# A change to a kernel

A Trainium2 kernel in raw Bass. Each change is traced through the code before it is run; then its result is given, and at the end why.

## The inputs

From the reference program:

~~~python
kernel_name = 'mk_decoder_postln_d1_seqx_r8_4dee4f'
~~~

The reference program's inputs, by name, type and shape:

~~~text
x: float32 [16, 56, 128]
ctx_768: float32 [16, 1500, 96]
L0_attn_in_proj_w: float32 [128, 288]
L0_attn_conv_w: float32 [4, 1, 288]
L0_attn_conv_b: float32 [288]
L0_attn_theta: float32 [1, 1, 32, 4, 4]
L0_attn_decay_slopes: float32 [28]
L0_attn_anchor_slopes: float32 [4]
L0_attn_score_scale: float32 [32]
L0_attn_deriv_logits: float32 [3]
L0_attn_norm_scale: float32 [32]
L0_attn_W_re: float32 [16, 4]
L0_attn_W_im: float32 [16, 4]
L0_attn_out_proj_w: float32 [128, 128]
L0_xattn_Wq: float32 [128, 128]
L0_xattn_bq: float32 [128]
L0_xattn_Wk: float32 [96, 128]
L0_xattn_bk: float32 [128]
L0_xattn_Wv: float32 [96, 128]
L0_xattn_bv: float32 [128]
L0_ffn_Wr: float32 [8, 128]
L0_ffn_br: float32 [8]
L0_ffn_W1: float32 [8, 512, 128]
L0_ffn_b1: float32 [8, 512]
L0_ffn_W2: float32 [8, 128, 512]
L0_ffn_b2: float32 [8, 128]
L0_ffn_gamma: float32 [128]
L0_ffn_beta: float32 [128]
~~~

## The kernel

This version passes the check below. Parts that the changes do not touch are left out, as marked.

~~~python
from contextlib import ExitStack
from math import log, pi, sqrt
import numpy as np
import concourse.bass as bass
from concourse import mybir
ALU = mybir.AluOpType
ACT = mybir.ActivationFunctionType
AX = mybir.AxisListType
F32 = mybir.dt.float32
F16 = mybir.dt.float16
U32 = mybir.dt.uint32
B, L, D = 16, 56, 128
K, H, M = 32, 4, 4
TAPS = 4
SK, DC = 1500, 96
E, F = 8, 512
T = B * L
HALVES = 2
HB = B // HALVES
HW = HB * L
PAIRS = B // 2
PT = 2 * L
PPH = PAIRS // HALVES
GAP = 64
GT = GAP + L
KP, KC = 125, 12
SN = 500
SB = SK // SN
FC = F // 128
HT = 128
WS = 16.0
MAGIC = 1.5 * 2.0 ** 23
LN_EPS = 1e-5
V_DOWN = 20
FIRST = [("w_in", 3 * D), ("conv_b", 3), ("theta", M), ("slope", 1), ("dist", L), ("score_scale", 1), ("deriv", 3)]
SMALL = [("norm_scale", 2 * M), ("w_ri", 2 * M * H), ("group_mask", D), ("ident", D), ("w_out", D), ("w_q", D), ("b_q", 1),
         ("w_k", DC + 1), ("w_v", D), ("w_r", E), ("b_r", E), ("gamma", D), ("beta", D), ("b_1", E * FC),
         ("b_2", D), ("iota", E)]
def places(names):
    at, n = {}, 0
    for name, width in names:
        at[name] = (n, n + width)
        n += width
    return at, n
class Own:
    def __init__(self, eng, sem):
        self.eng, self.sem, self.base, self.n = eng, sem, 0, 0
    def turn(self, base):
        self.base, self.n = base, 0
    def mark(self, ins):
        ins.then_inc(self.sem, 1)
        self.n += 1
        return self.base + self.n
    def need(self, value):
        self.eng.wait_ge(self.sem, value)
def decoder_kernel(nc, x_T, x_tok, ctx, ctx_T, first, conv_w, small, w_1, w_2, out):
    with ExitStack() as stack:
        def sb(name, shape, dt=F32):
            return stack.enter_context(nc.sbuf_tensor(name, shape, dt))
        def sem(name):
            return stack.enter_context(nc.semaphore(name))
        bank = stack.enter_context(nc.psum_tensor("bank", [128, 8, 512], F32))
# ... lines 63 to 66 left out
        convw_sb = sb("convw_sb", [128, 3, TAPS, D])
        def par(name, rows=128):
            a, b = at1[name] if name in at1 else at2[name]
            return (first_sb if name in at1 else small_sb)[0:rows, a:b]
# ... lines 71 to 75 left out
        reset = sb("reset", [128, M * HW])
# ... lines 77 to 95 left out
        sc = sb("sc", [128, HALVES, HW])
        gate = sb("gate", [128, HALVES, HW])
        ph_0 = sb("ph_0", [128, M, HW])
        pc_0 = sb("pc_0", [128, M, HW])
# ... lines 100 to 103 left out
        sums = sb("sums", [128, work])
        squares = sb("squares", [128, 2 * M * HW])
        y_gated = sb("y_gated", [128, HALVES, HW])
        poly = [sb("poly_0", [128, HW])[:], y_gated[:, 1, :]]
        ctx_slot = sb("ctx_slot", [KP, 2, 2, KC, DC])
# ... lines 109 to 121 left out
        rstd = sb("rstd", [PT, PAIRS])
        exp_sb = [squares[0:GT, s * SK:(s + 1) * SK] for s in range(2)]
        expT_sb = ph_0[0:KP].rearrange("p m w -> p (m w)")[:, 0:KC * GT].rearrange("p (c q) -> p c q", c=KC)
        w_raw = sb("w_raw", [128, 2, 2, F])
# ... lines 126 to 147 left out
        s_cw = [sem(f"conv_weights_loaded_{g}") for g in range(3)]
        s_xT = [sem(f"x_transposed_loaded_{c}") for c in range(HALVES)]
        s_par = sem("small_params_loaded")
        s_xtok = sem("x_tokens_loaded")
# ... lines 152 to 154 left out
        s_cst = sem("constants_set")
        s_ones = sem("context_ones_set")
        s_convw = sem("conv_folded")
        s_z = sem("z_done")
        s_xv = sem("values_read")
        s_sc = sem("scores_read")
        s_warm = sem("ones_for_warming")
        s_score = sem("score_clipped")
        s_p = sem("score_exp")
        s_sp = sem("small_act")
        s_sd = sem("small_dve")
        s_gate = sem("gate_read")
        s_phase = sem("phase_reduced")
        s_cos = sem("cosines_done")
        s_sin = sem("sines_done")
        s_turns = sem("whole_turns_done")
        s_poly = sem("weighted_polynomial_done")
        s_im = sem("sin_terms_done")
        s_re = sem("re_sums_done")
        s_ims = sem("im_sums_done")
        s_sq = sem("squares_done")
        s_blk = sem("group_weights_ready")
        s_y = sem("y_done")
        s_ss = sem("square_sums_done")
        s_v = sem("variance_ready")
        s_f = sem("factor_ready")
        s_yg = sem("y_gated_ready")
        s_o = sem("mix_out_done")
        s_var = sem("mix_variance_ready")
        s_rstd = sem("mix_rstd_ready")
        s_x1 = sem("x1_ready")
        s_x1t = sem("x1_turned")
        s_x1T = sem("x1T_ready")
        own_v, own_a, own_g = sem("vector_own"), sem("scalar_own"), sem("gpsimd_own")
        loop_v, loop_a, loop_g = sem("vector_attend_own"), sem("scalar_attend_own"), sem("gpsimd_attend_own")
        a_q, a_qsb, a_qk, a_qksb = sem("q_done"), sem("q_read"), sem("qk_done"), sem("qk_read")
        a_s, a_max, a_exp, a_t = sem("scores_done"), sem("max_done"), sem("weights_done"), sem("weights_turned")
        a_et, a_pv, a_u = sem("turned_read"), sem("context_sum_done"), sem("context_sum_read")
        a_ut, a_utsb, a_r = sem("context_sum_turned"), sem("context_sum_turned_read"), sem("values_done")
        a_vr, a_rden = sem("values_read_off_psum"), sem("inverse_sum_ready")
        a_res, a_rstd, a_x2 = sem("attended_stats_ready"), sem("attend_rstd_ready"), sem("x2_ready")
        a_x2t, a_x2T, a_x2s = sem("x2_turned"), sem("x2T_ready"), sem("x2_split")
        m_wl = sem("expert_weights_split")
# ... lines 198 to 211 left out
        VALUE, GATE, SCORE = range(3)
        Z_ORDER = [(0, VALUE), (0, SCORE), (1, VALUE), (1, SCORE), (0, GATE), (1, GATE)]
        Z = {cg: n for n, cg in enumerate(Z_ORDER)}
        Y_BANK, SS_BANK, O_BANK, T_BANK = (6, 4), (7, 5), (3, 6), (6, 6)
        def part(e, n):
            return (n % FC, n // FC) if isinstance(e, int) and e in (0, E - 1) else (n // HALVES, n % HALVES)
        LAST_BANK = (6, 7, 0, 1)
        C_EPS, C_HALFPI, C_FACTOR, C_ONE = range(4)
# ... lines 220 to 222 left out
            def taps(g):
                sp_.dma_start(convw_sb[:, g].rearrange("p k n -> p (k n)"),
                              conv_w[g * TAPS * D:(g + 1) * TAPS * D].partition_broadcast(128)).then_inc(s_cw[g], 16)
            taps(VALUE)
            def tokens(c):
                sp_.dma_start(xpad[:, c * HB:(c + 1) * HB], x_T[:, c * HB:(c + 1) * HB]).then_inc(s_xT[c], 16)
# ... lines 229 to 234 left out
            def ctx_pair(i, s):
                for j in range(2):
                    sp_.dma_start(ctxT_slot[0:DC, s, j, :], ctx_T[2 * i + j]).then_inc(s_ctxT[s], 16)
            def ctx_rows(i, s):
                for j in range(2):
                    sp_.dma_start(ctx_slot[:, s, j],
                                  ctx[2 * i + j]).then_inc(s_ctx[s], 16)
            def load_w(which, e, s):
                src = (w_1, w_2)[which][e]
                sp_.dma_start(w_raw[:, s, which, :], src).then_inc(s_w[2 * which + s], 16)
# ... lines 245 to 250 left out
            def next_ctx(i, s):
                sp_.wait_ge(a_s, i + 2)
                ctx_pair(i + 3, 1 - s)
                sp_.wait_ge(a_pv, i + 1)
                ctx_rows(i + 2, s)
# ... lines 256 to 273 left out
        def _(pe):
            def keep_warm(n, to=O_BANK[0]):
                for _ in range(n):
                    mm = pe.matmul(bank[:, to, 0:HW // 2], reset[:, 0:D], reset[:, 0:HW // 2], start=True,
                                   stop=True)
                return mm
            pe.wait_ge(s_warm, 1)
            keep_warm(4).then_inc(s_warm, 1)
            for c, g in Z_ORDER:
                if g == VALUE:
                    pe.wait_ge(s_xT[c], 16)
                pe.wait_ge(s_convw, (VALUE, SCORE, GATE).index(g) + 1)
                for k in range(TAPS):
                    mm = pe.matmul(bank[:, Z[c, g], 0:HW], w_conv[:, g, k, :],
                                   xpad[:, HB * c:HB * (c + 1), k:k + L], start=(k == 0), stop=(k == TAPS - 1))
                mm.then_inc(s_z, 1)
            def group_sums(c, n):
                pe.wait_ge(s_blk, 1)
                if c and n == 0:
                    pe.wait_ge(s_gate, 2)
                for j in range(n * M, n * M + M):
                    if j % 2 == 0:
                        pe.wait_ge((s_re, s_ims)[n], 2 * c + (j % M) // 2 + 1)
                    mm = pe.matmul(bank[:, Y_BANK[c], 0:HW], w_blk[:, j, :], sums[:, j * HW:(j + 1) * HW],
                                   start=(j == 0), stop=(j == 2 * M - 1))
                mm.then_inc(s_y, 1)
            def group_squares(c, first, last):
                for j in range(first, last):
                    if j % M == 0:
                        pe.wait_ge(s_sq, 2 * c + 1 + j // M)
                    mm = pe.matmul(bank[:, SS_BANK[c], 0:HW], par("group_mask"), squares[:, j * HW:(j + 1) * HW],
                                   start=(j == 0), stop=(j == 2 * M - 1))
                if last == 2 * M:
                    mm.then_inc(s_ss, 1)
            def project_out(c):
                pe.wait_ge(s_yg, c + 1)
                for j in range(PPH):
                    mm = pe.matmul(bank[0:PT, O_BANK[c], j * D:(j + 1) * D], y_gated[:, c, j * PT:(j + 1) * PT],
                                   par("w_out"), start=True, stop=True)
                mm.then_inc(s_o, 1)
            def turn_x1(c):
                pe.wait_ge(s_x1, c + 1)
                for j in range(PPH):
                    mm = pe.transpose(bank[:, T_BANK[c], j * PT:(j + 1) * PT], x1[:, c * PPH + j, :],
                                      ident[0:PT, 0:PT])
                mm.then_inc(s_x1t, 1)
            group_sums(0, 0)
            group_squares(0, 0, M)
            group_sums(0, 1)
            group_squares(0, M, 2 * M)
            group_sums(1, 0)
            group_sums(1, 1)
            project_out(0)
            def query(i):
                pe.matmul(bank[:, 7, 0:PT], par("w_q"), x1T[:, bass.ds(i * PT, PT)],
                          start=True, stop=True).then_inc(a_q, 1)
            def query_keys(i):
                pe.wait_ge(a_qsb, i + 1)
                pe.matmul(bank[0:DC + 1, 7, 128:128 + PT], par("w_k"), q_sb[:], start=True, stop=True).then_inc(a_qk, 1)
            def scores(i, s, turn):
                pe.wait_ge(a_qksb, i + 1)
                pe.wait_ge(s_ctxT[s], turn)
                for j, rows in ((0, GAP), (1, L)):
                    for n in range(SB):
                        mm = pe.matmul(bank[j * GAP:j * GAP + rows, n, 0:SN], qk_sb[:, j * L:j * L + rows],
                                       ctxT_slot[:, s, j, n * SN:(n + 1) * SN], start=True, stop=True)
                mm.then_inc(a_s, 1)
            def turn_weights(s, third):
                for c in range(4 * third, 4 * third + 4):
                    mm = pe.transpose(bank[0:KP, 3 + third, (c % 4) * GT:(c % 4 + 1) * GT],
                                      exp_sb[s][:, c * KP:(c + 1) * KP], ident[0:GT, 0:GT])
                mm.then_inc(a_t, 1)
            def context_sum(i, s, turn):
                pe.wait_ge(a_et, 3 * i + 3)
                pe.wait_ge(s_ctx[s], turn)
                for j, rows in ((0, GAP), (1, L)):
                    for c in range(KC):
                        mm = pe.matmul(bank[j * GAP:j * GAP + rows, 6, 0:DC],
                                       expT_sb[:, c, j * GAP:j * GAP + rows], ctx_slot[:, s, j, c, :],
                                       start=(c == 0), stop=(c == KC - 1))
                mm.then_inc(a_pv, 1)
            def turn_sum(i):
                pe.wait_ge(a_u, i + 1)
                pe.transpose(bank[0:DC + 1, 7, 256:256 + GT], u_sb[:], ident[0:GT, 0:GT]).then_inc(a_ut, 1)
            def values(i):
                pe.wait_ge(a_utsb, i + 1)
                pe.matmul(bank[0:PT, 6, 128:128 + D], uT_sb[:], par("w_v", DC + 1), start=True,
                          stop=True).then_inc(a_r, 1)
            def turn_x2(i):
                pe.wait_ge(a_x2, i + 1)
                pe.transpose(bank[:, 7, 384:384 + PT], x2_now[:], ident[0:PT, 0:PT]).then_inc(a_x2t, 1)
            def attend_turn(i, s, ctxT_next, ctx_last, stage=2, more=True, last=False):
                pe.wait_ge(a_exp, i + 1)
                if not last:
                    scores(i + 1, 1 - s, ctxT_next)
                if stage == 1:
# ... lines 370 to 372 left out
                        pe.wait_ge(a_x2T, i - 1)
                    query(i + 2)
                if stage:
                    if stage == 1:
                        pe.wait_ge(s_x1T, 2)
                    if stage == 2:
                        pe.wait_ge(a_vr, i - 1)
                    context_sum(i - 1, 1 - s, ctx_last)
                if more:
                    query_keys(i + 2)
                turn_weights(s, 0)
                turn_weights(s, 1)
                if stage:
                    if more:
                        pe.wait_ge(a_qksb, i + 3)
                    turn_sum(i - 1)
                turn_weights(s, 2)
                if stage:
                    values(i - 1)
                if stage == 2:
                    turn_x2(i - 2)
            group_squares(1, 0, M + 1)
            turn_x1(0)
            group_squares(1, M + 1, M + 2)
            pe.wait_ge(s_x1T, 1)
            query(0)
            group_squares(1, M + 2, M + 3)
            query_keys(0)
            group_squares(1, M + 3, 2 * M)
            pe.wait_ge(s_ones, 1)
            scores(0, 0, 32)
            query(1)
            project_out(1)
            query_keys(1)
            pe.wait_ge(a_qksb, 2)
            keep_warm(3)
            attend_turn(0, 0, 32, None, stage=0)
            pe.wait_ge(a_qksb, 3)
            attend_turn(1, 1, 64, 32, stage=1)
            with pe.Fori(1, PAIRS // 2 - 1) as t:
                attend_turn(2 * t, 0, 32 * t + 32, 32 * t)
                attend_turn(2 * t + 1, 1, 32 * t + 64, 32 * t + 32)
            attend_turn(PAIRS - 2, 0, 16 * PAIRS, 16 * PAIRS - 32, more=False)
            attend_turn(PAIRS - 1, 1, None, 16 * PAIRS, more=False, last=True)
            def hidden(e, s, n):
                f, c = part(e, n)
                for k, (w, x) in enumerate(((w1h, x2h), (w1h, x2l), (w1l, x2h))):
                    mm = pe.matmul(bank[:, n % 4, 0:HW], w[:, s, f * 128:(f + 1) * 128],
                                   x[:, c * HW:(c + 1) * HW], start=(k == 0), stop=(k == 2))
                mm.then_inc(m_l1, 1)
            def outs(e, s, n, last=False):
                half = n // 2
                if n == 0:
                    pe.wait_ge(m_wl, 2 * e + 2)
                if last and n % 2 == 0:
                    pe.wait_ge(m_hl, 8 * e + 4 + 4 * half)
                elif n == 0:
                    pe.wait_ge(m_hl, 8 * e + 8)
                if last and n < 2:
                    pe.wait_ge(m_acc, 2 * e + 1 + n)
                elif not last and n % 2 == 0:
                    pe.wait_ge(m_acc, 2 * e + 1 + half)
                for i in (2 * n, 2 * n + 1):
                    to, j = (LAST_BANK[n], i % 2) if last else (4 + 2 * s + half, i % PPH)
                    for f in range(FC):
                        for k, (h_, w_) in enumerate(((hh, w2h), (hh, w2l), (hl, w2h))):
                            mm = pe.matmul(bank[:, to, j * D:(j + 1) * D], h_[:, s, f, i, :],
                                           w_[:, s, f, :], start=(f == 0 and k == 0), stop=(f == FC - 1 and k == 2))
                if last:
                    mm.then_inc(m_last, 1)
                elif n % 2:
                    mm.then_inc(m_l2, 1)
            def logits(i):
                return pe.matmul(bank[0:PT, 4, i * E:(i + 1) * E], x2T[:, i * PT:(i + 1) * PT], par("w_r"),
                                 start=True, stop=True)
            pe.wait_ge(m_wl, 1)
# ... lines 449 to 455 left out
            hidden(0, 0, 2)
            keep_warm(2, 5)
            pe.wait_ge(a_x2T, PAIRS)
            turn_sum(PAIRS - 1)
            hidden(0, 0, 3)
            values(PAIRS - 1)
            for i in range(PAIRS - 1):
                logits(i)
            keep_warm(2, 5)
            turn_x2(PAIRS - 1)
            keep_warm(1, 5)
            pe.wait_ge(a_x2T, PAIRS + 1)
            logits(PAIRS - 1).then_inc(m_log, 1)
            keep_warm(2, 5)
            pe.wait_ge(a_x2s, 2 * PAIRS)
            for n in range(4, 8):
# ... lines 472 to 474 left out
            for i in range(PAIRS):
                mm = pe.transpose(bank[0:E, 4 + i // PPH, (i % PPH) * PT:(i % PPH + 1) * PT], rw[:, i, :],
                                  ident[0:PT, 0:PT])
            mm.then_inc(m_rt, 1)
            keep_warm(3, 7)
            pe.wait_ge(m_rwT, 1)
            for i in range(PAIRS):
                mm = pe.matmul(bank[0:PT, 6 + i // PPH, (i % PPH) * D:(i % PPH + 1) * D],
                               rwT[:, i * PT:(i + 1) * PT], par("b_2", E), start=True, stop=True)
            mm.then_inc(m_l2, 2)
            def two_hidden(e, s, n):
                for k in (2 * n, 2 * n + 1):
                    pe.wait_ge(m_relu, 8 * e + k - 3)
                    hidden(e, s, k)
            def expert_turn(e, s):
                pe.wait_ge(m_wl, 2 * e + 3)
                for n in range(4):
                    two_hidden(e + 1, 1 - s, n)
                    outs(e, s, n)
# ... lines 494 to 511 left out
        def _(act):
# ... lines 513 to 520 left out
            act.wait_ge(s_sd, 2)
            nc.scalar.activation(time_w[:], par("dist"), ACT.Exp, scale=sp[:, 3:4]).then_inc(s_sp, 1)
            act.wait_ge(s_in, 16)
            def read_values(c):
                act.wait_ge(s_z, Z[c, VALUE] + 1)
                nc.scalar.activation(xv[:, c, :], bank[:, Z[c, VALUE], 0:HW], ACT.Identity,
                                     bias=par("conv_b")[:, 0:1]).then_inc(s_xv, 1)
            def read_scores(c):
                act.wait_ge(s_z, Z[c, SCORE] + 1)
                act.wait_ge(s_sd, 3)
                nc.scalar.activation(sc[:, c, :], bank[:, Z[c, SCORE], 0:HW], ACT.Identity, bias=sbias[:],
                                     scale=par("score_scale")).then_inc(s_sc, 1)
            def exponentials(c):
                act.wait_ge(s_score, c + 1)
                nc.scalar.activation(sc[:, c, :], sc[:, c, :], ACT.Exp).then_inc(s_p, 1)
            def read_gates(c):
                act.wait_ge(s_z, Z[c, GATE] + 1)
                gr = own.mark(nc.scalar.activation(xg[:, c, :], bank[:, Z[c, GATE], 0:HW], ACT.Identity,
                                                   bias=par("conv_b")[:, 1:2]))
                own.need(gr)
                nc.scalar.activation(gate[:, c, :], xg[:, c, :], ACT.Tanh, scale=0.5).then_inc(s_gate, 1)
            def cosines(c):
                for k in range(2):
                    m = slice(2 * k, 2 * k + 2)
                    act.wait_ge(s_phase, 2 * c + k + 1)
                    a = own.mark(nc.scalar.activation(pc[c][:, m, :], ph[c][:, m, :], ACT.Abs))
                    own.need(a)
                    nc.scalar.activation(pc[c][:, m, :], pc[c][:, m, :], ACT.Sin, scale=-1.0,
                                         bias=cst[:, C_HALFPI:C_HALFPI + 1]).then_inc(s_cos, 1)
            def sines(c):
                for k in range(2):
                    m = slice(2 * k, 2 * k + 2)
                    nc.scalar.activation(ph[c][:, m, :], ph[c][:, m, :], ACT.Sin).then_inc(s_sin, 1)
            def square(c, n):
                act.wait_ge((s_re, s_ims)[n], 2 * c + 2)
                if c:
                    act.wait_ge(s_ss, c)
                w = slice(n * M * HW, (n + 1) * M * HW)
                nc.scalar.activation(squares[:, w], sums[:, w], ACT.Square).then_inc(s_sq, 1)
            def factor(c):
                act.wait_ge(s_v, c + 1)
                a = own.mark(nc.scalar.activation(sc[:, c, :], sc[:, c, :], ACT.Ln, scale=2.0 ** -V_DOWN))
                own.need(a)
                nc.scalar.activation(sc[:, c, :], sc[:, c, :], ACT.Exp, scale=-0.5,
                                     bias=cst[:, C_FACTOR:C_FACTOR + 1]).then_inc(s_f, 1)
            def inv_std(own_, var, tmp, to, done):
                a = own_.mark(nc.scalar.activation(tmp, var, ACT.Ln, bias=cst[0:PT, C_EPS:C_EPS + 1]))
                own_.need(a)
                nc.scalar.activation(to, tmp, ACT.Exp, scale=-0.5).then_inc(done, 1)
            def mix_inv_std(c):
                w = slice(c * PPH, (c + 1) * PPH)
                act.wait_ge(s_var, c + 1)
                inv_std(own, mv[:, w, 1], lnv[:, w], rstd[:, w], s_rstd)
            def x1T_copy(c):
                act.wait_ge(s_x1t, c + 1)
                nc.scalar.copy(x1T[:, c * HW:(c + 1) * HW], bank[:, T_BANK[c], 0:HW]).then_inc(s_x1T, 1)
            read_values(0)
            read_scores(0)
            read_values(1)
            exponentials(0)
            act.preload_act_table_set("trig_and_small")
            cosines(0)
            sines(0)
            read_scores(1)
            cosines(1)
            sines(1)
            act.preload_act_table_set("exp_and_others")
            exponentials(1)
            square(0, 0)
            square(0, 1)
            read_gates(0)
            read_gates(1)
            act.preload_act_table_set("natural_log_exp_and_others")
            square(1, 0)
            factor(0)
            square(1, 1)
            mix_inv_std(0)
            x1T_copy(0)
            loop = Own(act, loop_a)
            def queries(i):
                act.wait_ge(a_q, i + 1)
                nc.scalar.activation(q_sb[:], bank[:, 7, 0:PT], ACT.Identity, bias=qbias[:],
                                     scale=1.0 / sqrt(D)).then_inc(a_qsb, 1)
            def weights_exp(i, s):
                act.wait_ge(a_max, i + 1)
                nc.scalar.activation(exp_sb[s].rearrange("q (n k) -> q n k", n=SB), bank[0:GT, 0:SB, 0:SN], ACT.Exp,
                                     bias=neg_max[0:GT, :], accum_out=den[:, s:s + 1]).then_inc(a_exp, 1)
            def turned_sum(i):
                act.wait_ge(a_ut, i + 1)
                nc.scalar.copy(uT_sb[:].rearrange("d (j l) -> d j l", j=2),
                               bank[0:DC + 1, 7, 256:256 + 2 * GAP].rearrange("d (j l) -> d j l", j=2)[:, :, 0:L]
                               ).then_inc(a_utsb, 1)
            def attended_inv_std(i):
                act.wait_ge(a_res, i + 1)
                inv_std(loop, mv[:, 0, 1:2], lnv[:, 0:1], rstd[:, 0:1], a_rstd)
            def attend_turn(i, s, first=False, second=False, more=True, last=False):
                if second:
                    x1T_copy(1)
                if more:
                    queries(i + 2)
                if not last:
                    weights_exp(i + 1, 1 - s)
                act.wait_ge(a_t, 3 * i + 1)
# ... lines 624 to 629 left out
            queries(0)
            factor(1)
            queries(1)
            weights_exp(0, 0)
# ... lines 634 to 641 left out
            attend_turn(PAIRS - 2, 0, more=False)
            attend_turn(PAIRS - 1, 1, more=False, last=True)
            def relu(e, s, n):
                f, c = part(e, n)
                if n == 0:
                    act.wait_ge(m_b1, e + 1)
                act.wait_ge(m_l1, 8 * e + n + 1)
                nc.scalar.activation(hh[:, s, f, c * PPH:(c + 1) * PPH, 0:PT], bank[:, n % 4, 0:HW]
                                     .rearrange("p (j t) -> p j t", j=PPH), ACT.Relu, scale=1.0 / WS,
                                     bias=b1_now[:, s, f:f + 1])
            def relu_again(e, s, n, wait=True):
                f, c = part(e, n)
                if wait:
                    act.wait_ge(m_hl, 8 * e + n - 3)
                nc.scalar.activation(hid[:, n % 4, :], bank[:, n % 4, 0:HW], ACT.Relu, scale=1.0 / WS,
                                     bias=b1_now[:, s, f:f + 1]).then_inc(m_relu, 1)
            def b1_copy(e, s):
                a = at2["b_1"][0]
                nc.scalar.copy(b1_now[:, s, :], small_sb[:, bass.ds(a + FC * e, FC)]).then_inc(m_b1, 1)
            def first_relu(n):
                relu(0, 0, n)
                relu_again(0, 0, n, wait=n > 3)
# ... lines 664 to 674 left out
            def expert_turn(e, s):
                b1_copy(e, s)
                for n in range(2 * FC):
                    if n == 0:
                        act.wait_ge(m_l2, 2 * e)
                    relu(e, s, n)
                    relu_again(e, s, n)
# ... lines 682 to 685 left out
            def final_inv_std(q, second):
                w = slice(2 * q, 2 * q + 2)
                act.wait_ge(f_var, 2 * q + 1 + second)
                inv_std(own, mv[:, w, 1], lnv[:, w], rstd2[:, w] if second else rstd[:, w], f_rstd)
            def final_norm(q):
                act.wait_ge(f_bias, q + 1)
                for j in (2 * q, 2 * q + 1):
                    ins = nc.scalar.activation(x1[:, j, :], acc[:, j, :], ACT.Identity, bias=nmr[:, j:j + 1],
                                               scale=rstd2[:, j:j + 1])
                ins.then_inc(f_out, 1)
# ... lines 696 to 701 left out
        def _(dve):
            own = Own(dve, own_v)
            V = nc.vector
# ... lines 705 to 710 left out
            V.memset(cst[:, C_ONE:C_ONE + 1], 1.0).then_inc(s_cst, 1)
            def fold(g):
                dve.wait_ge(s_cw[g], 16)
                V.tensor_tensor(w_conv[:, g], par("w_in")[:, g * D:(g + 1) * D].unsqueeze(1)
                                .broadcast_to([128, TAPS, D]), convw_sb[:, g], ALU.mult).then_inc(s_convw, 1)
# ... lines 716 to 719 left out
            own.need(a)
            V.tensor_scalar(dsm[:, 0:3], par("deriv"), dsm[:, 3:4], None, ALU.subtract).then_inc(s_sd, 1)
            own.mark(V.tensor_scalar(theta_t[:], par("theta"), 1.0 / (2 * pi), None, ALU.mult))
            dve.wait_ge(s_sp, 3)
            a = own.mark(V.scalar_tensor_tensor(sp[:, 3:4], par("slope"), 0.0, sp[:, 2:3], ALU.max, ALU.add))
            own.need(a)
            V.tensor_scalar(sp[:, 3:4], sp[:, 3:4], -1.0, None, ALU.mult).then_inc(s_sd, 1)
            V.tensor_tensor(sbias[:], par("conv_b")[:, 2:3], par("score_scale"), ALU.mult).then_inc(s_sd, 1)
            a = own.mark(V.tensor_reduce(dsm[:, 7:8], dsm[:, 4:7], AX.X, ALU.add))
            own.need(a)
# ... lines 730 to 733 left out
            a = own.mark(V.tensor_scalar(dsm[:, 11:12], dsm[:, 10:11], -1.0, None, ALU.mult))
            fold(SCORE)
            fold(GATE)
            own.need(1)
            dve.wait_ge(s_warm, 2)
            own.mark(V.memset(reset[:].rearrange("p (n l) -> p n l", l=L)[:, :, 0:1], 0.0))
            dve.wait_ge(s_par, 16)
            V.tensor_scalar(qbias[:], par("b_q"), 1.0 / sqrt(D), None, ALU.mult).then_inc(s_sd, 1)
            a = own.mark(V.tensor_tensor(w_rin[:], par("w_ri").rearrange("p (j h) -> p j h", j=2 * M),
                                         par("norm_scale").unsqueeze(2).broadcast_to([128, 2 * M, H]), ALU.mult))
            own.need(a)
            for j in range(2 * M):
                ins = V.tensor_tensor(w_blk[:, j, :].rearrange("p (k h) -> p k h", k=K),
                                      w_rin[:, j, :].unsqueeze(1).broadcast_to([128, K, H]),
                                      par("group_mask").rearrange("p (k h) -> p k h", k=K), ALU.mult)
            ins.then_inc(s_blk, 1)
            W = M * HW
            def clip(c):
                dve.wait_ge(s_sc, c + 1)
                V.tensor_scalar(sc[:, c, :], sc[:, c, :], 20.0, -20.0, ALU.min, ALU.max).then_inc(s_score, 1)
            def gates(c):
                dve.wait_ge(s_gate, c + 1)
                own.mark(V.scalar_tensor_tensor(gate[:, c, :], gate[:, c, :], 1.0, xg[:, c, :], ALU.add, ALU.mult))
            def weights(c):
                pw = terms[:, 2 * W:2 * W + HW]
                q0 = poly[c]
                a = own.mark(V.tensor_scalar(q0, xv[:, c, :], dsm[:, 11:12], dsm[:, 9:10], ALU.mult, ALU.add))
                own.need(a)
                a = own.mark(V.tensor_tensor(q0, q0, xv[:, c, :], ALU.mult))
                dve.wait_ge(s_p, c + 1)
                dve.wait_ge(s_sp, 4)
                b = own.mark(V.tensor_tensor(pw.rearrange("p (b l) -> p b l", b=HB),
                                             sc[:, c, :].rearrange("p (b l) -> p b l", b=HB),
                                             time_w[:].unsqueeze(1).broadcast_to([128, HB, L]), ALU.mult))
                own.need(b)
                V.scalar_tensor_tensor(q0, q0, dsm[:, 8:9], pw, ALU.add, ALU.mult).then_inc(s_poly, 1)
            def phases(c, k, between=None):
                part_ = ph[c][:, 2 * k:2 * k + 2, :]
                if c == 0:
                    if k == 0:
                        dve.wait_ge(s_xv, 1)
                    for m in (2 * k, 2 * k + 1):
                        a = own.mark(V.tensor_scalar(ph[c][:, m, :], xv[:, c, :], theta_t[:, m:m + 1], MAGIC,
                                                     ALU.mult, ALU.add))
                    own.need(a)
                    a = own.mark(V.tensor_scalar(part_, part_, -MAGIC, 2 * pi, ALU.add, ALU.mult))
                    own.need(a)
                for m in (2 * k, 2 * k + 1):
                    a = own.mark(V.scalar_tensor_tensor(ph[c][:, m, :], xv[:, c, :], par("theta")[:, m:m + 1],
                                                        ph[c][:, m, :], ALU.mult, ALU.subtract))
                if between:
                    between()
                own.need(a)
                V.tensor_scalar(part_, part_, 3.1415925, -3.1415925, ALU.min, ALU.max).then_inc(s_phase, 1)
            W2 = 2 * HW
            def cos_terms(c, k):
                dve.wait_ge(s_cos, 2 * c + k + 1)
                dve.wait_ge(s_poly, c + 1)
                return own.mark(V.tensor_tensor(terms[:, k * W2:(k + 1) * W2].rearrange("p (m w) -> p m w", m=2),
                                                pc[c][:, 2 * k:2 * k + 2, :],
                                                poly[c].unsqueeze(1).broadcast_to([128, 2, HW]), ALU.mult))
            def scan(at, k):
                w = slice(at + k * W2, at + (k + 1) * W2)
                return V.tensor_tensor_scan(sums[:, w], reset[:, 0:W2], terms[:, w], 0.0, ALU.mult, ALU.add)
            def scan_re(c, terms_ready):
                for k in range(2):
                    own.need(terms_ready[k])
                    if c and k == 0:
                        dve.wait_ge(s_y, 2 * c - 1)
                        dve.wait_ge(s_sq, 2 * c - 1)
                    scan(0, k).then_inc(s_re, 1)
                return own.mark(V.tensor_tensor_scan(sums[:, 2 * W:2 * W + HW], reset[:, 0:HW],
                                                     terms[:, 2 * W:2 * W + HW], 0.0, ALU.mult, ALU.add))
            def scan_im(c):
                for k in range(2):
                    dve.wait_ge(s_im, 2 * c + k + 1)
                    if c and k == 0:
                        dve.wait_ge(s_y, 2 * c)
                        dve.wait_ge(s_sq, 2 * c)
                    scan(W, k).then_inc(s_ims, 1)
            def denominator(c, weights_summed):
                own.need(weights_summed)
                a = own.mark(V.tensor_scalar(sc[:, c, :], sums[:, 2 * W:2 * W + HW], 1e-4, sqrt(LN_EPS),
                                             ALU.max, ALU.mult))
                own.need(a)
                return own.mark(V.tensor_tensor(sc[:, c, :], sc[:, c, :], sc[:, c, :], ALU.mult))
            def split(which, e, s, turn, own_):
                raw = w_raw[:, s, which, :]
                high, low = ((w1h[:, s, :], w1l[:, s, :]),
                             (w2h[:, s].rearrange("p f d -> p (f d)"), w2l[:, s].rearrange("p f d -> p (f d)")))[which]
                dve.wait_ge(s_w[2 * which + s], turn)
                a = own_.mark(V.tensor_scalar(high, raw, WS, None, ALU.mult))
                own_.need(a)
                V.scalar_tensor_tensor(low, raw, WS, high, ALU.mult, ALU.subtract).then_inc(m_wl, 1)
            def variance(c):
                dve.wait_ge(s_ss, c + 1)
                own.need(dens[c])
                V.scalar_tensor_tensor(sc[:, c, :], bank[:, SS_BANK[c], 0:HW], 1.0 / (2 * H * M), sc[:, c, :],
                                       ALU.mult, ALU.add).then_inc(s_v, 1)
            def gated(c):
                dve.wait_ge(s_f, c + 1)
                a = own.mark(V.tensor_tensor(gate[:, c, :], gate[:, c, :], sc[:, c, :], ALU.mult))
                own.need(a)
                V.tensor_tensor(y_gated[:, c, :], bank[:, Y_BANK[c], 0:HW], gate[:, c, :], ALU.mult).then_inc(s_yg, 1)
            def mixed(c):
                w = slice(c * PPH, (c + 1) * PPH)
                dve.wait_ge(s_o, c + 1)
                a = own.mark(V.tensor_tensor(x1[:, w, :], bank[0:PT, O_BANK[c], 0:PPH * D]
                                             .rearrange("p (j d) -> p j d", j=PPH), xtok[:, w, :], ALU.add))
                own.need(a)
                for j in range(c * PPH, (c + 1) * PPH):
                    a = own.mark(V.bn_stats(stat[:, j, :], x1[:, j, :]))
                own.need(a)
                for j in range(c * PPH, (c + 1) * PPH):
                    ins = V.bn_aggr(mv[:, j, :], stat[:, j, :])
                ins.then_inc(s_var, 1)
            def mixed_norm(c):
                dve.wait_ge(s_rstd, c + 1)
                for j in range(c * PPH, (c + 1) * PPH):
                    ins = V.tensor_scalar(x1[:, j, :], x1[:, j, :], mv[:, j, 0:1], rstd[:, j:j + 1],
                                          ALU.subtract, ALU.mult)
                ins.then_inc(s_x1, 1)
            phases(0, 0, between=lambda: clip(0))
            phases(0, 1)
            weights(0)
            terms_ready = [cos_terms(0, 0)]
            dve.wait_ge(s_turns, 1)
            phases(1, 0)
            terms_ready.append(cos_terms(0, 1))
            phases(1, 1)
            b = scan_re(0, terms_ready)
            clip(1)
            scan_im(0)
            dens = [denominator(0, b)]
            weights(1)
            b = scan_re(1, [cos_terms(1, 0), cos_terms(1, 1)])
            variance(0)
            gates(0)
            scan_im(1)
            dens.append(denominator(1, b))
            gated(0)
            gates(1)
            split(0, 0, 0, 16, own)
            dve.wait_ge(s_xtok, 16)
            mixed(0)
            mixed_norm(0)
            V.memset(carrier[:], 0.0).then_inc(a_x2T, 1)
            loop = Own(dve, loop_v)
            def query_keys(i):
                dve.wait_ge(a_qk, i + 1)
                V.tensor_copy(qk_sb[:], bank[0:DC + 1, 7, 128:128 + PT]).then_inc(a_qksb, 1)
            def maximum(i):
                dve.wait_ge(a_s, i + 1)
                V.tensor_reduce(neg_max[0:GT, :], bank[0:GT, 0:SB, 0:SN], AX.XY, ALU.max,
                                negate=True).then_inc(a_max, 1)
            def x2T_copy(i):
                dve.wait_ge(a_x2t, i + 1)
                V.tensor_copy(x2T[:, bass.ds(i * PT, PT)], bank[:, 7, 384:384 + PT]).then_inc(a_x2T, 1)
            def inverse(i, s):
                dve.wait_ge(a_exp, i + 1)
                V.reciprocal(rden[:, s:s + 1], den[:, s:s + 1]).then_inc(a_rden, 1)
            def sum_copy(i, s):
                dve.wait_ge(a_rden, i + 1)
                dve.wait_ge(a_pv, i + 1)
                V.tensor_scalar(u_sb[:, 0:DC], bank[0:GT, 6, 0:DC], rden[:, s:s + 1], None, ALU.mult).then_inc(a_u, 1)
            def turned_copy(i):
                for n in (1, 2):
                    dve.wait_ge(a_t, 3 * i + n + 1)
                    V.tensor_copy(expT_sb[:, 4 * n:4 * n + 4, :], bank[0:KP, 3 + n, 0:4 * GT]
                                  .rearrange("p (c q) -> p c q", c=4)).then_inc(a_et, 1)
            def attended(i, check=True):
                dve.wait_ge(a_r, i + 1)
                V.tensor_tensor(res[:], bank[0:PT, 6, 128:128 + D],
                                x1[:, bass.ds(i, 1), :].rearrange("p i d -> p (i d)"), ALU.add).then_inc(a_vr, 1)
                dve.wait_ge(a_vr, i + 1)
                a = loop.mark(V.bn_stats(stat[:, 0, :], res[:]))
# ... lines 910 to 916 left out
                V.tensor_scalar(x2_now[:], res[:], mv[:, 0, 0:1], rstd[:, 0:1], ALU.subtract,
                                ALU.mult).then_inc(a_x2, 1)
            def attend_turn(i, s, stage=2, more=True, last=False):
                if not last:
                    maximum(i + 1)
                inverse(i, s)
# ... lines 923 to 933 left out
            split(1, 0, 0, 16, own)
            gated(1)
            maximum(0)
            query_keys(1)
# ... lines 938 to 947 left out
            attend_turn(PAIRS - 2, 0, more=False)
            attend_turn(PAIRS - 1, 1, more=False, last=True)
            def hidden_low(e, s, n):
                f, c = part(e, n)
                dve.wait_ge(m_relu, 8 * e + n + 1)
                w = slice(c * PPH, (c + 1) * PPH)
                V.tensor_tensor(hl[:, s, f, w, 0:PT], hid[:, n % 4, :].rearrange("p (j t) -> p j t", j=PPH),
                                hh[:, s, f, w, 0:PT], ALU.subtract).then_inc(m_hl, 1)
            def add_outs(e, s, half):
                dve.wait_ge(m_l2, 2 * e + half + 3)
                dve.wait_ge(m_acc, 2 * e + half + 3)
                for j in range(PPH):
                    i = half * PPH + j
                    ins = V.scalar_tensor_tensor(acc[:, i, :], bank[0:PT, 4 + 2 * s + half, j * D:(j + 1) * D],
                                                 rws[:, i, bass.ds(e, 1)], acc[:, i, :], ALU.mult, ALU.add)
                ins.then_inc(m_acc, 1)
# ... lines 964 to 991 left out
            def spread(x):
                return x.unsqueeze(2).broadcast_to([PT, PAIRS, E])
# ... lines 994 to 1034 left out
            def stats(q):
                for j in (2 * q, 2 * q + 1):
                    a = own.mark(V.bn_stats(stat[:, j, :], acc[:, j, :]))
                own.need(a)
                for j in (2 * q, 2 * q + 1):
                    a = V.bn_aggr(mv[:, j, :], stat[:, j, :])
                a.then_inc(f_var, 1)
            def last_outs(q):
                dve.wait_ge(m_last, q + 1)
                dve.wait_ge(m_acc, 2 * E + 1 + q // 2)
                for j in (2 * q, 2 * q + 1):
                    a = own.mark(V.scalar_tensor_tensor(acc[:, j, :], bank[0:PT, LAST_BANK[q], (j % 2) * D:
                                                                           (j % 2 + 1) * D],
                                                        rws[:, j, E - 1:E], acc[:, j, :], ALU.mult, ALU.add))
                own.need(a)
                stats(q)
                dve.wait_ge(f_var, 2 * q + 1)
                for j in (2 * q, 2 * q + 1):
                    a = own.mark(V.scalar_tensor_tensor(acc[:, j, :], acc[:, j, :], mv[:, j, 0:1], par("gamma", PT),
                                                        ALU.subtract, ALU.mult))
                return a
            def last_sum(q, normed):
                own.need(normed)
                dve.wait_ge(m_x2b, 1)
                dve.wait_ge(f_rstd, 2 * q + 1)
                for j in (2 * q, 2 * q + 1):
                    a = own.mark(V.scalar_tensor_tensor(acc[:, j, :], acc[:, j, :], rstd[:, j:j + 1], x2b[:, j, :],
                                                        ALU.mult, ALU.add))
                own.need(a)
                stats(q)
            def final_bias(q):
                w = slice(2 * q, 2 * q + 2)
                dve.wait_ge(f_rstd, 2 * q + 2)
                V.scalar_tensor_tensor(nmr[:, w], mv[:, w, 0], -1.0, rstd2[:, w], ALU.mult, ALU.mult).then_inc(f_bias, 1)
# ... lines 1069 to 1089 left out
            final_bias(2)
            last_sum(3, a)
            dve.wait_ge(f_rstd, 8)
            for j in (PAIRS - 2, PAIRS - 1):
                ins = V.tensor_scalar(x1[:, j, :], acc[:, j, :], mv[:, j, 0:1], rstd2[:, j:j + 1],
                                      ALU.subtract, ALU.mult)
            ins.then_inc(f_last, 1)
        @block.gpsimd
        def _(pool):
            own = Own(pool, own_g)
            G = nc.gpsimd
            G.memset(ctxT_slot[DC:DC + 1], 1.0).then_inc(s_ones, 1)
            pool.wait_ge(s_ones, 1)
            pool.wait_ge(s_cst, 1)
            pool.wait_ge(s_xv, 2)
            pool.wait_ge(s_sd, 2)
            for m in range(M):
                a = own.mark(G.tensor_scalar(ph[1][:, m, :], xv[:, 1, :], theta_t[:, m:m + 1], MAGIC,
                                             ALU.mult, ALU.add))
            own.need(a)
            G.tensor_scalar(ph[1], ph[1], -MAGIC, 2 * pi, ALU.add, ALU.mult).then_inc(s_turns, 1)
            for c in range(HALVES):
                for k in range(2):
                    pool.wait_ge(s_sin, 2 * c + k + 1)
                    if k == 0:
                        pool.wait_ge(s_poly, c + 1)
                    if c:
                        pool.wait_ge(s_ims, 2 * c - 1 + k)
                    at = M * HW + 2 * k * HW
                    G.tensor_tensor(terms[:, at:at + 2 * HW].rearrange("p (m w) -> p m w", m=2),
                                    ph[c][:, 2 * k:2 * k + 2, :], poly[c].unsqueeze(1).broadcast_to([128, 2, HW]),
                                    ALU.mult).then_inc(s_im, 1)
            loop = Own(pool, loop_g)
            def keep(i):
                pool.wait_ge(a_x2, i + 1)
                G.tensor_copy(x2[:, bass.ds(i, 1), :].rearrange("p i d -> p (i d)"), x2_now[:]).then_inc(a_x2s, 1)
                pool.wait_ge(a_x2T, i + 2)
                xs = bass.ds(i * PT, PT)
                a = loop.mark(G.tensor_copy(x2h[:, xs], x2T[:, xs]))
                loop.need(a)
                G.tensor_tensor(x2l[:, xs], x2T[:, xs], x2h[:, xs], ALU.subtract).then_inc(a_x2s, 1)
            with pool.Fori(0, PAIRS) as i:
                loop.turn(i)
                keep(i)
            pool.wait_ge(a_x2s, 2 * PAIRS)
            G.tensor_tensor(x2b, x2, par("beta", PT).unsqueeze(1).broadcast_to([PT, PAIRS, D]),
                            ALU.add).then_inc(m_x2b, 1)
            for x in (hh, hl):
                G.memset(x.rearrange("p s f j t -> p (s f j) t")[:, :, PT:HT], 0.0).then_inc(m_pad, 1)
    return nc
def kernel(x, ctx_768, L0_attn_in_proj_w, L0_attn_conv_w, L0_attn_conv_b, L0_attn_theta, L0_attn_decay_slopes,
           L0_attn_anchor_slopes, L0_attn_score_scale, L0_attn_deriv_logits, L0_attn_norm_scale, L0_attn_W_re,
           L0_attn_W_im, L0_attn_out_proj_w, L0_xattn_Wq, L0_xattn_bq, L0_xattn_Wk, L0_xattn_bk, L0_xattn_Wv,
           L0_xattn_bv, L0_ffn_Wr, L0_ffn_br, L0_ffn_W1, L0_ffn_b1, L0_ffn_W2, L0_ffn_b2, L0_ffn_gamma,
# ... lines 1144 to 1146 left out
    def f32(a):
        return np.asarray(a)
    def rows(a):
        return np.broadcast_to(f32(a).reshape(1, -1), (128, f32(a).size))
    def pad(a):
        a = f32(a)
        return np.concatenate([a, np.zeros((128 - a.shape[0], a.shape[1]), a.dtype)])
# ... lines 1154 to 1161 left out
    small = {
# ... lines 1163 to 1169 left out
        "norm_scale": np.tile(ns, (K, 1)),
        "w_ri": np.tile(w_ri.reshape(H, 2 * M * H), (K, 1)),
        "group_mask": (group[:, None] == group[None]).astype(np.float32),
        "ident": np.eye(128, dtype=np.float32),
        "w_out": f32(L0_attn_out_proj_w),
# ... lines 1175 to 1200 left out
    args = [nc.dram_tensor(name, a.shape, mybir.dt.from_np(a.dtype), kind="ExternalInput").ap()
            for name, a in arrays.items()]
    out = nc.dram_tensor("out", (PT, PAIRS, D), F32, kind="ExternalOutput").ap()
# ... lines 1204 to 1207 left out
~~~

## The check

Each version is built for the chip and then run in the instruction-level simulator with its race detector on. The run must end, and the outputs must be finite and agree with the reference within bounds. A version can fail by a data race, a semaphore race, a deadlock, NaN or inf, wrong values, a read of memory that it has not written, or a refusal by the build. The simulator fills memory that was never written with NaN and refuses most reads of bytes that still belong to an earlier tile.

## Change 1, to the kernel above

~~~diff
--- before.py
+++ after.py
@@ -173,6 +173,7 @@
         s_re = sem("re_sums_done")
         s_ims = sem("im_sums_done")
         s_sq = sem("squares_done")
+        s_fold = sem("squares_folded")
         s_blk = sem("group_weights_ready")
         s_y = sem("y_done")
         s_ss = sem("square_sums_done")
@@ -299,11 +300,13 @@
                 mm.then_inc(s_y, 1)
             def group_squares(c, first, last):
                 for j in range(first, last):
-                    if j % M == 0:
-                        pe.wait_ge(s_sq, 2 * c + 1 + j // M)
-                    mm = pe.matmul(bank[:, SS_BANK[c], 0:HW], par("group_mask"), squares[:, j * HW:(j + 1) * HW],
-                                   start=(j == 0), stop=(j == 2 * M - 1))
-                if last == 2 * M:
+                    n, m = divmod(j, M // 2)
+                    if m == 0:
+                        pe.wait_ge(s_fold, 2 * c + 1 + n)
+                    mm = pe.matmul(bank[:, SS_BANK[c], 0:HW], par("group_mask"),
+                                   squares[:, (n * M + m) * HW:(n * M + m + 1) * HW],
+                                   start=(j == 0), stop=(j == M - 1))
+                if last == M:
                     mm.then_inc(s_ss, 1)
             def project_out(c):
                 pe.wait_ge(s_yg, c + 1)
@@ -317,13 +320,14 @@
                     mm = pe.transpose(bank[:, T_BANK[c], j * PT:(j + 1) * PT], x1[:, c * PPH + j, :],
                                       ident[0:PT, 0:PT])
                 mm.then_inc(s_x1t, 1)
+            pe.wait_ge(s_phase, 1)
+            keep_warm(8, to=SS_BANK[0])
             group_sums(0, 0)
+            group_sums(0, 1)
             group_squares(0, 0, M)
-            group_sums(0, 1)
-            group_squares(0, M, 2 * M)
             group_sums(1, 0)
+            project_out(0)
             group_sums(1, 1)
-            project_out(0)
             def query(i):
                 pe.matmul(bank[:, 7, 0:PT], par("w_q"), x1T[:, bass.ds(i * PT, PT)],
                           start=True, stop=True).then_inc(a_q, 1)
@@ -391,14 +395,14 @@
                     values(i - 1)
                 if stage == 2:
                     turn_x2(i - 2)
-            group_squares(1, 0, M + 1)
+            group_squares(1, 0, 1)
             turn_x1(0)
-            group_squares(1, M + 1, M + 2)
+            group_squares(1, 1, 2)
             pe.wait_ge(s_x1T, 1)
             query(0)
-            group_squares(1, M + 2, M + 3)
+            group_squares(1, 2, 3)
             query_keys(0)
-            group_squares(1, M + 3, 2 * M)
+            group_squares(1, 3, M)
             pe.wait_ge(s_ones, 1)
             scores(0, 0, 32)
             query(1)
@@ -591,8 +595,8 @@
             read_gates(0)
             read_gates(1)
             act.preload_act_table_set("natural_log_exp_and_others")
+            factor(0)
             square(1, 0)
-            factor(0)
             square(1, 1)
             mix_inv_std(0)
             x1T_copy(0)
@@ -804,8 +808,8 @@
                     scan(0, k).then_inc(s_re, 1)
                 return own.mark(V.tensor_tensor_scan(sums[:, 2 * W:2 * W + HW], reset[:, 0:HW],
                                                      terms[:, 2 * W:2 * W + HW], 0.0, ALU.mult, ALU.add))
-            def scan_im(c):
-                for k in range(2):
+            def scan_im(c, ks=(0, 1)):
+                for k in ks:
                     dve.wait_ge(s_im, 2 * c + k + 1)
                     if c and k == 0:
                         dve.wait_ge(s_y, 2 * c)
@@ -866,12 +870,14 @@
             scan_im(0)
             dens = [denominator(0, b)]
             weights(1)
-            b = scan_re(1, [cos_terms(1, 0), cos_terms(1, 1)])
+            terms_ready = [cos_terms(1, 0), cos_terms(1, 1)]
+            gates(0)
+            b = scan_re(1, terms_ready)
             variance(0)
-            gates(0)
-            scan_im(1)
+            scan_im(1, [0])
+            gated(0)
+            scan_im(1, [1])
             dens.append(denominator(1, b))
-            gated(0)
             gates(1)
             split(0, 0, 0, 16, own)
             dve.wait_ge(s_xtok, 16)
@@ -1108,7 +1114,7 @@
                                              ALU.mult, ALU.add))
             own.need(a)
             G.tensor_scalar(ph[1], ph[1], -MAGIC, 2 * pi, ALU.add, ALU.mult).then_inc(s_turns, 1)
-            for c in range(HALVES):
+            def sin_terms(c):
                 for k in range(2):
                     pool.wait_ge(s_sin, 2 * c + k + 1)
                     if k == 0:
@@ -1119,6 +1125,16 @@
                     G.tensor_tensor(terms[:, at:at + 2 * HW].rearrange("p (m w) -> p m w", m=2),
                                     ph[c][:, 2 * k:2 * k + 2, :], poly[c].unsqueeze(1).broadcast_to([128, 2, HW]),
                                     ALU.mult).then_inc(s_im, 1)
+            def fold(c):
+                for n in range(2):
+                    pool.wait_ge(s_sq, 2 * c + 1 + n)
+                    at = n * M * HW
+                    G.tensor_tensor(squares[:, at:at + 2 * HW], squares[:, at:at + 2 * HW],
+                                    squares[:, at + 2 * HW:at + 4 * HW], ALU.add).then_inc(s_fold, 1)
+            sin_terms(0)
+            fold(0)
+            sin_terms(1)
+            fold(1)
             loop = Own(pool, loop_g)
             def keep(i):
                 pool.wait_ge(a_x2, i + 1)
~~~

### Trace

1. Hunks in order.
 - New semaphore `s_fold`.
 - `group_squares`: now four matmuls per half, waiting on `s_fold`, reading columns `(n * M + m) * HW`; `s_ss` fires when `last == M`.
 - PE prologue: `pe.wait_ge(s_phase, 1)` and `keep_warm(8, to=SS_BANK[0])` (bank 7). Both `group_sums(0, ·)` come before the squares, and `project_out(0)` (bank 3) comes before `group_sums(1, 1)`.
 - PE before attention: the half-1 squares split as (0,1), (1,2), (2,3), (3,M).
 - ACT: `factor(0)` goes ahead of `square(1, 0)`.
 - DVE: `scan_im` takes `ks`; `gates(0)` precedes `scan_re(1)`; `gated(0)` sits between the two `scan_im(1)` parts.
 - Pool: the loop becomes `sin_terms(c)`; `fold(c)` adds halves of `squares` in place and increments `s_fold`.

2. Arithmetic of the fold. HW = 8·56 = 448 and `squares` has 3584 columns. For n=0, `at`=0: columns 0:896 gain 896:1792. For n=1, `at`=1792: 1792:2688 gain 2688:3584. PE j=0,1 read blocks 0 and 1; j=2,3 give n=1 and read blocks 4 and 5. Each block holds m plus m+2, so the sum under `group_mask` covers all eight squares. `start` is at j=0 and `stop` at j=3. The values are those of eight matmuls up to rounding.

3. Fold counts. Half 0 waits for `s_fold` 1 and 2, half 1 for 3 and 4. Pool makes them as fold(0) n=0, n=1, then fold(1) n=0, n=1. Only Pool increments it, and each core takes instructions in order, so the second add cannot complete ahead of the first. `s_ss` becomes 1 at `group_squares(0, 0, M)` and 2 only at `group_squares(1, 3, M)`; the calls with last = 1, 2, 3 do not fire it. No mixed increments arise.

4. Is the fold legal on GpSimd? It is an fp32 `tensor_tensor` add with SBUF operands only. Output and first input are the same range on the same partitions, element by element, so no core reads another core's partitions. It waits for `s_sq` 2c+1+n, so ACT's square has landed.

5. Can `square(1, 0)` overwrite `squares` while fold(0) or PE still uses it? It has `act.wait_ge(s_ss, c)`, value 1. PE raises that after matmuls that waited for `s_fold` 2. That covers both adds and all PE reads. Later `exp_sb` aliases `squares`: `weights_exp(0, 0)` waits for `a_max` 1, from `a_s` 1, from `scores(0, 0, 32)`, issued after the last `group_squares(1, 3, M)`. Matmuls complete in program order, and the last half waited for `s_fold` 4. This reuse is ordered too.

6. New `keep_warm(8, to=SS_BANK[0])`. It writes bank 7, columns 0:224, and reads `reset`. DVE rewrites columns of `reset` with 0.0 after `s_warm` 2; might PE read during that? That memset is `own.mark`ed, and the following `own.need(a)` after `w_rin` counts it, before `phases(0, 0)` raises `s_phase`. The wait for `s_phase` 1 therefore covers it. Z uses banks 0 to 5, so no other engine is in bank 7; the next bank-7 writer is PE's own `start` matmul.
 - Can the wait block? `phases(0, 0)` needs `s_xv` 1 and, through `clip(0)`, `s_sc` 1. Both come from Z matmuls issued ahead of the wait.

7. `project_out(0)` earlier. Bank 3 held Z (1, SCORE), read by `read_scores(1)`. `s_yg` 1 comes from `gated(0)`, after DVE's `clip(1)` waited for `s_sc` 2, so that read is over. The open group of `group_sums(1, ·)` is in bank 4; a `start` in bank 3 clears bits only in its own bank, as the Trainium skill's PSUM page states. Bank 4 (old (0, GATE)) and bank 5 are covered by the unchanged `s_gate` 2 wait in `group_sums(1, 0)`. DVE's `mixed(0)` reads bank 3 after `s_o` 1 while PE is in banks 4 and 5. No collision appears.

8. `gates(0)` then `gated(0)`: same-engine read after write of `gate[:, 0]`. In the old order, the denominator's `own.need(a)` counted `gates(0)` before `gated(0)`. Now `denominator(1, b)` follows `gated(0)`. Does anything else close it? `scan_re` needs only the earlier `terms_ready` marks, and `variance(0)` needs `dens[0]`, also earlier; neither counts `gates(0)`.
 - `gated(0)` begins with `dve.wait_ge(s_f, c + 1)`. `s_f` 1 comes from `factor(0)`, which waited for `s_v` 1, raised by completion of `variance(0)`. That instruction is behind `gates(0)` in the DVE queue, with three scans between.
 - Is a later instruction's completion evidence for the earlier one? The Trainium skill's VectorE page says that a semaphore or one intervening DVE op removes the stale read; its PSUM page says the queue is strict FIFO. The kernel relies on this elsewhere: in `stats`, only the second `bn_aggr` raises `f_var`, and DVE then reads both `mv` rows. The dependency is closed by `s_v` → `s_f`.

9. Other operands of `gated(0)`. `sc[:, 0]` is ready at `s_f` 1. Bank 6 is complete: `scan_im(1, [0])` waited for `s_y` 2. It writes `y_gated[:, 0]`, whereas `poly[1]` is `y_gated[:, 1, :]`, which Pool's `sin_terms(1)` may still be reading. The halves are disjoint. `gated(1)` remains after the whole of `scan_im(1)`, which waited for `s_im` 4.

10. Split `scan_im(1)`. k=0 waits for `s_im` 3, `s_y` 2, `s_sq` 2; k=1 for `s_im` 4, with the overwrite waits already passed on the same queue. `terms` is protected in Pool by `s_ims` 1 and 2.

11. Deadlock search.
 - Pool: fold(0) needs `s_sq` 2, from `square(0, 1)`, which needs `s_ims` 2, which needs only `sin_terms(0)`. Preceding `sin_terms(1)` is harmless.
 - ACT reaches the squares after `exponentials(1)`, needing `clip(1)`, which is before `scan_im(0)`.
 - DVE `gates(0)` needs `s_gate` 1, after `square(0, 1)`; satisfied.
 - `variance(0)` needs `s_ss` 1: PE needs `s_ims` 2 and `s_fold` 2, available.
 - ACT `factor(0)` needs `s_v` 1, raised before DVE wants anything from half-1 squares.
 - PE `project_out(0)` needs `s_yg` 1. `gated(0)` needs `s_f` 1 and `s_im` 3, neither waiting on `group_sums(1, 1)`.
 - `square(1, 1)` needs `s_ims` 4, after `gated(0)`. `fold(1)` then gives `s_fold` 3 and 4.
 - `turn_x1(0)` needs only `s_fold` 3 and `s_x1` 1. `mix_inv_std(0)` follows `square(1, 1)`, and `mixed(0)` does not wait on ACT before `s_var`. No cycle.

12. Left-out lines hold further aliases (`terms`, `ph[1]`); the verdict does not rest on them. PE's later progress still follows `s_sq`, now through `s_fold`, so releases taken from it remain at least as late. One semaphore adds little.

13. Weighing. No fault was found. The riskiest new access is `gated(0)` reading `gate[:, 0]` without the counted `own.need`; `dve.wait_ge(s_f, c + 1)`, fed by the later `variance(0)`, closes it. Second is the in-place fold, closed by the `s_ss` wait in `square`. The forecast is that this version passes.

Verdict before the run: it passes the check (chance of passing: 86 in 100).

### Result

The version passed the check.

## Why change 1 passed

A near version failed with a data race:

~~~text
RaceCondition: Single-core race (core 0)
READ(reset) without proper synchronization with prior op WRITE(reset) which is DVE instruction #22, but this READ is only synchronized with DVE instructions through #21.
Prior Instruction I-1821 : DVE Memset wait:S[ones_for_warming]>=2 out=[dt.float32@reset_set:[[1792, 128], [56, 32]]] mode=Const constant=0  update:S[vector_own]++1
Current Instruction I-234 :  PE Matmult out=[dt.float32@bank_set+3584:[[4096, 128], [1, 224]]] in=[dt.float32@reset_set:[[1792, 128], [1, 224]], dt.float32@reset_set:[[1792, 128], [1, 128]]] start_tensor_calc=True stop_tensor_calc=True tile_size=(128, 128) tile_position=(0, 0) 
~~~

From that version to this one:

~~~diff
--- before.py
+++ after.py
@@ -321,4 +321,5 @@
                                       ident[0:PT, 0:PT])
                 mm.then_inc(s_x1t, 1)
+            pe.wait_ge(s_phase, 1)
             keep_warm(8, to=SS_BANK[0])
             group_sums(0, 0)
~~~

The place where it could most easily have broken is the new `keep_warm(8, to=SS_BANK[0])`. It reads `reset`, part of which DVE rewrites with 0.0 once `s_warm` reaches 2.

`pe.wait_ge(s_phase, 1)` keeps it right. The memset is `own.mark`ed, and the `own.need(a)` after `w_rin` counts it. `phases(0, 0)` raises `s_phase` later on the same engine, so PE's wait covers the memset.

The near version lacks only that wait. Its message names I-1821, the DVE memset (#22), against I-234, a PE matmul reading 224 and 128 columns of `reset` and writing `bank_set+3584`, which is 7·512, bank 7. PE was ordered only through DVE #21, likely `fold(GATE)`: the Z matmuls' largest `s_convw` wait is 3, and `fold(GATE)` is the printed DVE operation before the memset.

The original kernel printed no `keep_warm` there. `keep_warm(4)` precedes the memset through `s_warm`.

The rule comes from the message and the code: a cross-engine read needs a wait that follows the write's completion, or the write needs a wait that follows the read's, as the memset has for `keep_warm(4)`. The Trainium skill's overview likewise says engines synchronise only through semaphores. What the near version would do on a chip was not run.

The trace in hindsight. The forecast was right. Step 6 decided it: it asked whether PE reads `reset` during the memset and closed that with the `s_phase` wait, exactly what the near version lacks.

Step 11 is false in two phrases. "which needs only `sin_terms(0)`": `scan_im(0)` also sits behind `clip(1)`, which waits for `s_sc` 2, and behind the `s_turns` wait. "`turn_x1(0)` needs only `s_fold` 3 and `s_x1` 1": PE must first pass `group_sums(1, 1)`, which waits for `s_ims` 4. Neither closes a cycle.

The pass settles, for the simulator, the doubt in step 8 about `gates(0)` and the in-place fold of steps 4 and 5. Step 12 touched left-out lines without resting on them. Its phrase "releases taken from it remain at least as late" is false as written: `s_o` 1 is now raised before `group_sums(1, 1)`, where it used to come after. `mixed(0)`, which waits for it, still follows both parts of `scan_im(1)` on DVE.

To carry over. When a change inserts warming matmuls earlier in PE's queue, check every buffer they read for a later rewrite by another engine, and find the PE wait whose increment follows that rewrite's completion, or that engine's wait for the matmuls ahead of its rewrite.
